# A change to a kernel

A Trainium2 kernel in raw Bass. Each change is traced through the code before it is run; then its result is given, and at the end why.

## The inputs

From the reference program:

~~~python
kernel_name = 'mk_seq_preln_d2_jaxref_r8_1d0784'
~~~

The reference program's inputs, by name, type and shape:

~~~text
L0_attn_x: float32 [2, 1024, 128]
L0_attn_Wq: float32 [128, 128]
L0_attn_Wk: float32 [128, 128]
L0_attn_Wv: float32 [128, 128]
L0_attn_Wo: float32 [128, 128]
L0_attn_W_gamma: float32 [16]
L0_attn_b_gamma: float32 [16]
L0_attn_W_lambda: float32 [16]
L0_attn_b_lambda: float32 [16]
L0_ffn_router_w: float32 [16, 128]
L0_ffn_bias: float32 [16]
L0_ffn_gate_w: float32 [16, 128, 128]
L0_ffn_up_w: float32 [16, 128, 128]
L0_ffn_down_w: float32 [16, 128, 128]
L0_ffn_sh_gate_w: float32 [128, 256]
L0_ffn_sh_up_w: float32 [128, 256]
L0_ffn_sh_down_w: float32 [256, 128]
L1_attn_A: float32 [128, 128]
L1_attn_B: float32 [128, 128]
L1_attn_C: float32 [128, 128]
L1_attn_gamma: float32 [128]
L1_attn_beta: float32 [128]
L1_ffn_q_w: float32 [128, 128]
L1_ffn_q_b: float32 [128]
L1_ffn_k_w: float32 [128, 64]
L1_ffn_k_b: float32 [64]
L1_ffn_v_w: float32 [128, 64]
L1_ffn_v_b: float32 [64]
L1_ffn_o_w: float32 [128, 128]
L1_ffn_o_b: float32 [128]
L1_ffn_router_w: float32 [128, 8]
L1_ffn_router_b: float32 [8]
L1_ffn_w1: float32 [8, 128, 256]
L1_ffn_b1: float32 [8, 256]
L1_ffn_w2: float32 [8, 256, 128]
L1_ffn_b2: float32 [8, 128]
~~~

## The kernel

This version passes the check below. Parts that the changes do not touch are left out, as marked.

~~~python
from contextlib import ExitStack
import concourse.bass as bass
from concourse import mybir
F32 = mybir.dt.float32
I32 = mybir.dt.int32
F16 = mybir.dt.float16
BF16 = mybir.dt.bfloat16
ALU = mybir.AluOpType
ACT = mybir.ActivationFunctionType
AX = mybir.AxisListType.X
B, T, D = 2, 1024, 128
P = 128
NT = B * T // P
TB = T // P
CH = 512
# ... lines 16 to 22 stand in the diff
HG = 4
NHG = H3 // HG
LN_EPS = 1e-5
ZSCALE = 64.0
RSQRT_SEED = float(0x5F3759DF)
class Chain:
    def __init__(self, eng, sem, base=0):
        self.eng, self.sem, self.base, self.n = eng, sem, base, 0
    def __call__(self, ins):
        self.n += 1
        ins.then_inc(self.sem, 1)
        self.eng.wait_ge(self.sem, self.base + self.n)
        return ins
# ... lines 36 to 40 left out
        link(nc.vector.scalar_tensor_tensor(out=t, in0=x, scalar=-0.5, in1=t, op0=ALU.mult, op1=ALU.mult))
        link(nc.vector.scalar_tensor_tensor(out=y, in0=t, scalar=1.5, in1=y, op0=ALU.add, op1=ALU.mult))
def ln_moments(nc, link, stats, small):
    mean, rstd, dif, cv = (small[:, k, :] for k in range(4))
    nc.vector.tensor_tensor(dif, stats[:, :, 1], stats[:, :, 4], ALU.subtract)
    nc.vector.tensor_tensor(mean, stats[:, :, 1], stats[:, :, 4], ALU.add)
    link(nc.vector.tensor_tensor(cv, stats[:, :, 2], stats[:, :, 5], ALU.add))
    nc.vector.tensor_scalar(mean, mean, 0.5, None, ALU.mult)
    nc.vector.tensor_scalar(cv, cv, 1.0 / D, LN_EPS, ALU.mult, ALU.add)
    link(nc.vector.tensor_tensor(dif, dif, dif, ALU.mult))
    link(nc.vector.scalar_tensor_tensor(out=cv, in0=dif, scalar=0.25, in1=cv, op0=ALU.mult, op1=ALU.add))
    rsqrt(nc, link, rstd, cv, dif)
def layer_norm(nc, link, dst, src, stats, small, done, n=NT):
    for i in range(n):
        ins = nc.vector.bn_stats(stats[:, i, :], src[:, i, :])
    link(ins)
    ln_moments(nc, link, stats, small)
# ... lines 58 to 63 stand in the diff
        def sb(name, shape, dt=F32):
            return ctx.enter_context(nc.sbuf_tensor(name, shape, dt))
        def sem(name):
            return ctx.enter_context(nc.semaphore(name))
        banks = ctx.enter_context(nc.psum_tensor("banks", [P, 8, 512], F32))
        ps = [banks[:, i, :] for i in range(8)]
        m = {
            "x": sb("x", [P, NT, D]), "xn": sb("xn", [P, NT, D]), "xT": sb("xT", [P, B * T]),
            "stats": sb("stats", [P, NT, 6]), "small": sb("small", [P, 4, NT]),
            "ident": sb("ident", [P, P]), "banks": banks,
        }
# ... lines 75 to 86 stand in the diff
        stored = sem("stored")
        with nc.Block() as block:
            @block.sync
            def _(sp):
                o = out.rearrange("b (i p) d -> p (b i) d", p=P)
                for c in range(NC):
                    sp.dma_start(o[:, 4 * c:4 * c + 4, :], m["x"][:, 4 * c:4 * c + 4, :]).then_inc(stored, 16)
                sp.wait_ge(stored, 16 * NC)
def scoped(nc, own):
    def sb(name, shape, dt=F32):
        return own.enter_context(nc.sbuf_tensor(name, shape, dt))
    def sem(name):
        return own.enter_context(nc.semaphore(name))
    return sb, sem
def gated_recurrence(nc, own, a, m, g, ps):
    sb, sem = scoped(nc, own)
    x, xn, xT, stats, small, ident = (m[k] for k in ("x", "xn", "xT", "stats", "small", "ident"))
# ... lines 104 to 106 left out
    par = sb("par", [P, 4, H1])
# ... lines 108 to 117 left out
    S = sb("S", [P, 2, T])
    qS = sb("qS", [P, 2, T])
    ld_w, ld_p, ld_o = sem("a_ld_w"), sem("a_ld_p"), sem("a_ld_o")
    dve, xn_done, xT_ps, xT_done = sem("a_dve"), sem("a_xn"), sem("a_xT_ps"), sem("a_xT")
    rep, proj, proj_out, kt_ps, ksq_done, s_done = (sem("a_" + n) for n in
                                                     ("rep", "proj", "proj_out", "kt", "ksq", "s"))
    z_done, th_done, gate_done, exp_ps, rho_out, u_done = (sem("a_" + n) for n in
                                                          ("z", "th", "gate", "exp", "rho", "u"))
    rho_spread, g_spread = sem("a_rho_spread"), sem("a_g_spread")
    k_ps, w_done, S_done, qS_done, o_ps = (sem("a_" + n) for n in ("kps", "w", "S", "qS", "o"))
    def spread(gate):
        return gate.rearrange("p i (h o) -> p (i h) o", o=1).broadcast_to([P, NT * H1, DK])
    with nc.Block() as block:
        @block.sync
        def _(sp):
            xin = a["x"].rearrange("b (i p) d -> p (b i) d", p=P)
            for c in range(NC):
                sp.dma_start(x[:, 4 * c:4 * c + 4, :], xin[:, 4 * c:4 * c + 4, :]).then_inc(g["ld_x"][c], 16)
# ... lines 136 to 182 left out
        def _(pe):
# ... lines 184 to 200 left out
            for c in range(NC):
# ... lines 202 to 207 left out
                for k in range(2):
                    for i in range(4):
                        mm = nc.tensor.transpose(ps[2 * (c % 2) + k][:, P * i:P * i + P],
# ... lines 211 to 217 left out
            def key_column(n):
                if n >= 2:
                    pe.wait_ge(w_done, n - 1)
                for h in range(2):
                    c = T * (n // DK) + CH * h
                    mm = nc.tensor.matmul(ps[2 * (n % 2) + h][:], wk_rep[:, n % DK, :], xT[:, c:c + CH],
# ... lines 224 to 226 left out
            for n in range(B * DK):
# ... lines 228 to 231 left out
                for i in range(TB):
                    mm = nc.tensor.matmul(ps[4 + 2 * b + i // 4][:, P * (i % 4):P * (i % 4) + P],
# ... lines 234 to 237 left out
        def _(ve):
# ... lines 239 to 258 left out
            for k in range(2):
                link(nc.vector.tensor_tensor(gat[:, k], s1[:], bc(2 * k), ALU.mult))
                ins = nc.vector.tensor_tensor(gat[:, k], gat[:, k], bc(2 * k + 1), ALU.add)
                if k == 0:
                    link(ins)
            ins.then_inc(z_done, 1)
            ve.wait_ge(th_done, 1)
# ... lines 266 to 272 left out
            for c in range(NC):
                ve.wait_ge(exp_ps, 2 * c + 2)
                cols = slice(CH * c, CH * c + CH)
                nc.vector.tensor_tensor(uT[:, cols], vT[:, cols], ps[2 * (c % 2) + 1][:], ALU.mult).then_inc(u_done, 1)
            ve.wait_ge(u_done, NC)
            ve.wait_ge(rho_out, NC)
            for n in range(B * DK):
                b = n // DK
                ve.wait_ge(k_ps, n + 1)
                for h in range(2):
                    ins = nc.vector.tensor_tensor(w[:, n % 2, CH * h:CH * h + CH],
                                                  uT[:, T * b + CH * h:T * b + CH * h + CH],
                                                  ps[2 * (n % 2) + h][:], ALU.mult)
                ins.then_inc(w_done, 1)
# ... lines 287 to 289 left out
                nc.vector.tensor_tensor_scan(S[:, n % 2, :], rhoE[:, T * b:T * b + T], w[:, n % 2, :], 0.0,
                                             ALU.mult, ALU.add).then_inc(S_done, 1)
            for b in range(B):
                ve.wait_ge(o_ps, DK * (b + 1))
                for h in range(2):
                    i = TB * b + 4 * h
                    xs = x[:, i:i + 4, :].rearrange("p i d -> p (i d)")
                    nc.vector.tensor_tensor(xs, xs, ps[4 + 2 * b + h][:], ALU.add)
def turn_tiles(nc, eng, ps, src, ident, ready, turned, first=0):
    for i in range(first, first + NT):
        eng.wait_ge(ready, i + 1)
        nc.tensor.transpose(ps[i // 4][:, P * (i % 4):P * (i % 4) + P], src[:, i, :], ident[:]).then_inc(turned, 1)
# ... lines 302 to 308 stand in the diff
    low_g = sb("b_low_g", [P, NG, NG])
    sc = sb("b_sc", [P, NT, E0])
    s = sb("b_s", [P, NT, E0])
    gs = sb("b_gs", [P, 6, NT, NG])
# ... lines 313 to 327 stand in the diff
            sp.dma_start(rw[:], a["router0"]).then_inc(ld_c, 16)
            sp.dma_start(bias[:], a["bias0"].rearrange("(o e) -> o e", o=1).broadcast_to([P, E0])).then_inc(ld_c, 16)
            sp.dma_start(low_e[:].rearrange("p i j -> p (i j)"),
# ... lines 331 to 344 stand in the diff
                act.wait_ge(xT_ps, 4 * c + 4)
                nc.scalar.copy(xT[:, CH * c:CH * c + CH], ps[c][:]).then_inc(xT_done, 1)
            act.wait_ge(logit, 1)
# ... lines 348 to 358 stand in the diff
            pe.wait_ge(ld_c, 64)
            pe.wait_ge(xT_done, NC)
            for i in range(NT):
# ... lines 362 to 393 stand in the diff
            nc.vector.memset(tot[:], 0.0).then_inc(hu_done, 2)
            nc.vector.memset(rk[:], 0.0).then_inc(acc_done, 2)
            layer_norm(nc, link, xn, x, stats, small, xn_done)
            ve.wait_ge(esig, 1)
            flat = lambda t: t.rearrange("p i e -> p (i e)")
            link(nc.vector.tensor_scalar(flat(sc[:]), flat(sc[:]), 1.0, None, ALU.add))
            link(nc.vector.reciprocal(flat(sc[:]), flat(sc[:])))
            link(nc.vector.tensor_tensor(s[:], sc[:], bias[:].rearrange("p (o e) -> p o e", o=1).broadcast_to([P, NT, E0]),
# ... lines 402 to 415 left out
            link(nc.vector.tensor_tensor(s_g, s_g, keep_e, ALU.mult))
            link(nc.vector.tensor_scalar(flat(keep), flat(keep), 1.0, None, ALU.subtract))
            link(nc.vector.tensor_tensor(s_g, s_g, keep_e, ALU.add))
            ranks(nc, link, rk[:], s[:], rank, low_e, E0)
            link(nc.vector.tensor_scalar(flat(rk[:]), flat(rk[:]), float(K0), None, ALU.is_lt))
            link(nc.vector.tensor_tensor(sc[:], sc[:], rk[:], ALU.mult))
            link(nc.vector.tensor_reduce(tot[:], sc[:], AX, ALU.add))
# ... lines 423 to 454 stand in the diff
    other = val.rearrange("p t (o j) -> p t o j", o=1).broadcast_to([P, NT, n, n])
    own = val.rearrange("p t (i o) -> p t i o", o=1).broadcast_to([P, NT, n, n])
    lower = low[:].rearrange("p (o i) j -> p o (i j)", o=1).broadcast_to([P, NT, n * n])
    nc.vector.tensor_tensor(gt, other, own, ALU.is_gt)
    link(nc.vector.tensor_tensor(eq, other, own, ALU.is_equal))
    link(nc.vector.tensor_tensor(scratch[:, 1, :, 0:n * n], scratch[:, 1, :, 0:n * n], lower, ALU.mult))
    link(nc.vector.tensor_tensor(gt, gt, eq, ALU.add))
    link(nc.vector.tensor_reduce(out, gt, AX, ALU.add))
# ... lines 463 to 470 stand in the diff
    gb = sb("c_gb", [P, 2, D])
    h1 = sb("c_h1", [P, RING, B], F16)
# ... lines 473 to 557 stand in the diff
            link(ins)
            ln_moments(nc, link, stats, small)
            for i in range(NT):
                ins = nc.vector.tensor_scalar(xn[:, i, :], ps[i // 4][:, P * (i % 4):P * (i % 4) + P],
                                              small[:, 0, i:i + 1], small[:, 1, i:i + 1], ALU.subtract, ALU.mult)
            link(ins)
            whole = lambda k: gb[:, k, :].rearrange("p (o e) -> p o e", o=1).broadcast_to([P, NT, D])
# ... lines 565 to 567 left out
def attention_experts(nc, own, a, m, g, ps):
    sb, sem = scoped(nc, own)
# ... lines 570 to 576 left out
GROUPS = B * NHG
UNITS = HG * TB
AHEAD = 4
PIECES = 4
PIECE = T // PIECES
TURN_AT = 6
MAX_AT = UNITS - 2
READ = 2 * PIECES
# ... lines 585 to 593 left out
def attention(nc, own, a, m, g, ps, mla):
    sb, sem = scoped(nc, own)
    x, xn, xT, stats, small, ident = (m[k] for k in ("x", "xn", "xT", "stats", "small", "ident"))
# ... lines 597 to 621 left out
    ld_c, dve, xn_done, xT_ps, xT_done = (sem("d_" + n) for n in ("ldc", "dve", "xn", "xT_ps", "xT"))
    qk_ps, qk_done, split, v_ps, v_done, hs_in = (sem("d_" + n) for n in ("qk_ps", "qk", "split", "v_ps", "v", "hs"))
    r_ps, r_out, km_done, qh_done, vs_done = (sem("d_" + n) for n in ("r_ps", "r_out", "km", "qh", "vs"))
    s_ps, s_max, m_done, qm_ps, qm_out = (sem("d_" + n) for n in ("s_ps", "smax", "m", "qm_ps", "qm_out"))
    e_ps, e_done, pv, ot_done, ot_ps, ao_done = (sem("d_" + n) for n in ("e_ps", "e", "pv", "ot", "ot_ps", "ao"))
# ... lines 627 to 640 left out
    with nc.Block() as block:
# ... lines 642 to 701 left out
        def _(pool):
# ... lines 703 to 705 left out
            nc.gpsimd.tensor_tensor(x[:], x[:], xn[:], ALU.add).then_inc(hs_in, 1)
            def one_head_rows(dst, side, n, done):
                for hh in range(HG):
                    src = rows[:, side, bass.ds(n, 1), :].rearrange("p o t -> p (o t)")
                    nc.gpsimd.tensor_tensor(dst[:, hh, :], src, col[:, 3 + hh:4 + hh].broadcast_to([P, T]), ALU.mult).then_inc(done, 1)
# ... lines 711 to 713 left out
            pool.wait_ge(ld_c, LOADS)
# ... lines 715 to 718 left out
            pool.wait_ge(v_done, B)
            pool.wait_ge(vs_done, 1)
            values_of(0, 0)
            def group(n, k, more):
                if more:
                    pool.wait_ge(s_ps, n * (2 * UNITS) + 2 * UNITS)
                    one_head_rows(qh[:, k], 0, n + 2, qh_done)
                pool.wait_ge(e_ps, n * UNITS + 1)
                one_head_rows(km[:, 1 - k], 1, n + 1, km_done)
                pool.wait_ge(pv, n * (TB * PIECES) + (READ + 1))
# ... lines 729 to 735 left out
        def _(pe):
            turn_tiles(nc, pe, ps, xn, ident, xn_done, xT_ps)
            pe.wait_ge(ld_c, LOADS)
            for c in range(NC):
                pe.wait_ge(xT_done, c + 1)
                nc.tensor.matmul(ps[4 + c][:], wqk[:], xT[:, CH * c:CH * c + CH], start=True, stop=True).then_inc(qk_ps, 1)
# ... lines 742 to 745 left out
            def spread(i):
                n, side, h = SPREADS[i]
                c = (n // NHG) * T + CH * h
                if i >= 6:
                    pe.wait_ge(r_out, i - 5)
                for k in range(PARTS):
                    if i < 4:
                        pe.wait_ge(split, PARTS * (c // CH) + k + 1)
# ... lines 754 to 774 stand in the diff
                for h in range(2):
                    nc.tensor.matmul(ps[h][:], idb[:], rows[:, 0, bass.ds(n, 1), CH * h:CH * h + CH].rearrange("p o t -> p (o t)"),
                                     start=True, stop=False, skip_group_check=True)
                    for i in range(4):
                        st = 4 * h + i
                        mm = nc.tensor.matmul(ps[h][:, P * i:P * i + P], mrow[:, st].rearrange("p h c -> p (h c)"), idb[:],
                                              start=False, stop=True, skip_group_check=True)
                    mm.then_inc(qm_ps, 1)
            def weights(n, k, u):
                tt, hh = u // HG, u % HG
                if not isinstance(n, int) or n or u >= 2:
                    pe.wait_ge(e_done, n * UNITS + (u - 1))
                for h in range(2):
                    mm = nc.tensor.matmul(ps[2 + 2 * (u % 2) + h][:], km[:, k, hh, P * tt:P * tt + P],
                                          qm[:, k, CH * h:CH * h + CH], start=True, stop=True)
                mm.then_inc(e_ps, 1)
            def values(n, k, v):
                tt, piece = v // PIECES, v % PIECES
                if piece == 0:
                    pe.wait_ge(e_done, n * UNITS + HG * (tt + 1))
                c = PIECE * piece
                for hh in range(HG):
                    mm = nc.tensor.matmul(ps[6 + c // CH][32 * hh:32 * hh + 32, c % CH:c % CH + PIECE], vs[:, k, tt, hh, :],
# ... lines 798 to 800 left out
                mm.then_inc(pv, 1)
            def turn_outputs(n, seen):
                pe.wait_ge(ot_done, n * 2 + 2)
                pe.wait_ge(s_max, seen)
                for i in range(TB):
                    mm = nc.tensor.transpose(ps[i // 4][:, P * (i % 4):P * (i % 4) + P], ot[:, P * i:P * i + P], ident[:])
                mm.then_inc(ot_ps, 1)
            def group(n, k, before, after):
                seen = lambda u: n * (2 * UNITS) + (2 * UNITS + 2 * (u + AHEAD))
                for u in range(UNITS):
# ... lines 811 to 817 stand in the diff
                        pe.wait_ge(vs_done, n + 2)
                    if u >= PIECES:
# ... lines 820 to 832 stand in the diff
                spread(i)
            pe.wait_ge(qh_done, HG)
            pe.wait_ge(v_done, B)
            done = 4
            for u in range(UNITS):
                scores(0, 0, u)
                while done < len(SPREADS) and done < 4 + (u + 1):
# ... lines 840 to 850 left out
            pe.wait_ge(ao_done, GROUPS - 1)
            turn_outputs(GROUPS - 1, GROUPS * 2 * UNITS)
            pe.wait_ge(ao_done, GROUPS)
            for i in range(NT):
                nc.tensor.transpose(ps[i // 4][0:LAT, P * (i % 4):P * (i % 4) + P], ao[:, i, :], ident[:]).then_inc(aoT_ps, 1)
            for c in range(NC):
                pe.wait_ge(aoT_done, c + 1)
                nc.tensor.matmul(ps[4 + c][:], wo[:], aoT[:, CH * c:CH * c + CH], start=True, stop=True).then_inc(mla_ps, 1)
        @block.vector
        def _(ve):
# ... lines 861 to 863 left out
            for c in range(NC):
# ... lines 865 to 871 left out
                if c == 0:
                    ve.wait_ge(ld_c, LOADS)
                    for b in range(B):
                        ve.wait_ge(v_ps, NT)
                        nc.vector.tensor_tensor(vall[:, NHG * b:NHG * b + NHG].rearrange("p g s h k -> p s g (h k)"),
                                                ps[b][:].rearrange("p (s g e) -> p s g e", s=TB, g=NHG),
                                                vb[:].rearrange("p (o g e) -> p o g e", o=1, g=NHG).broadcast_to([P, TB, NHG, HG * KPH]),
                                                ALU.add).then_inc(v_done, 1)
# ... lines 880 to 931 left out
    sb, sem = scoped(nc, own)
    x, ident = m["x"], m["ident"]
    wt = sb("e_wt", [P, 2, 4, D])
# ... lines 935 to 943 left out
    tot = sb("e_tot", [P, NT])
    combT = sb("e_combT", [E1, B * T])
    act_ = sb("e_act", [P, 2, 2, CH])
    ld_c, ld_w = sem("e_ld_c"), [sem("e_ld_w0"), sem("e_ld_w1")]
    b_cur = sem("e_b_cur")
    dve, logit, arg, ex_done, comb_done = (sem("e_" + n) for n in ("dve", "logit", "arg", "ex", "comb"))
    cT_ps, cT_done, b_ps, h_ps, act_done, y_ps, acc_done = (sem("e_" + n) for n in
                                                           ("cT_ps", "cT", "b_ps", "h", "act", "y", "acc"))
# ... lines 952 to 1006 left out
            def up(k, e, c):
                if k or c >= 2:
                    pe.wait_ge(act_done, e * (2 * NC) + 2 * (c - 1))
                for h in range(2):
                    nc.tensor.matmul(ps[2 * (c % 2) + h][:], wt[:, k, h, :], mla[:, CH * c:CH * c + CH],
                                     start=True, stop=True).then_inc(h_ps, 1)
            def down(k, e, c):
                pe.wait_ge(act_done, e * (2 * NC) + (2 * c + 2))
                pe.wait_ge(acc_done, e * NC + (c + 1))
                for i in range(4):
                    for h in range(2):
                        mm = nc.tensor.matmul(ps[4 + c % 2][:, P * i:P * i + P], act_[:, c % 2, h, P * i:P * i + P],
                                              wt[:, k, 2 + h, :], start=(h == 0), stop=(h == 1))
                mm.then_inc(y_ps, 1)
# ... lines 1021 to 1110 left out
~~~

## The check

Each version is built for the chip and then run in the instruction-level simulator with its race detector on. The run must end, and the outputs must be finite and agree with the reference within bounds. A version can fail by a data race, a semaphore race, a deadlock, NaN or inf, wrong values, a read of memory that it has not written, or a refusal by the build. The simulator fills memory that was never written with NaN and refuses most reads of bytes that still belong to an earlier tile.

## Change 1, to the kernel above

~~~diff
--- before.py
+++ after.py
@@ -16,7 +16,9 @@
 NC = B * T // CH
 H1, DK = 16, 8
 E0, NG, TKG, K0, NSH = 16, 4, 2, 4, 2
-W0 = E0 + NSH
+WR = 4
+SEG = 256
+SEGS = T // SEG
 H3, KPH = 16, 4
 LAT = H3 * KPH
 E1, TOPK = 8, 2
@@ -58,6 +60,9 @@
     for i in range(n):
         nc.vector.tensor_scalar(dst[:, i, :], src[:, i, :], small[:, 0, i:i + 1], small[:, 1, i:i + 1],
                                 ALU.subtract, ALU.mult).then_inc(done, 1)
+def seg_tiles(c):
+    n = SEG // P
+    return [b * TB + c * n + q for b in range(B) for q in range(n)]
 def build(nc, a, out, stage):
     ctx = ExitStack()
     with ctx:
@@ -75,12 +80,15 @@
         g = {"ld_x": [sem(f"ld_x{i}") for i in range(NC)], "ld_id": sem("ld_id")}
         with ExitStack() as own:
             gated_recurrence(nc, own, a, m, g, ps)
-        if stage >= 2:
-            with ExitStack() as own:
-                grouped_experts(nc, own, a, m, g, ps)
-        if stage >= 3:
-            with ExitStack() as own:
-                gelu_recurrence(nc, own, a, m, g, ps)
+        with ExitStack() as both:
+            m["wt"] = both.enter_context(nc.sbuf_tensor("wt", [P, WR, 3, D], F32))
+            m["comb"] = both.enter_context(nc.sbuf_tensor("comb", [P, NT, E0], F32))
+            if stage >= 2:
+                with ExitStack() as own:
+                    grouped_experts(nc, own, a, m, g, ps)
+            if stage >= 3:
+                with ExitStack() as own:
+                    gelu_recurrence(nc, own, a, m, g, ps)
         if stage >= 4:
             with ExitStack() as own:
                 attention_experts(nc, own, a, m, g, ps)
@@ -302,7 +310,8 @@
 def grouped_experts(nc, own, a, m, g, ps):
     sb, sem = scoped(nc, own)
     x, xn, xT, stats, small, ident = (m[k] for k in ("x", "xn", "xT", "stats", "small", "ident"))
-    wt = sb("b_wt", [P, 2, 3, D])
+    wt, comb = m["wt"], m["comb"]
+    wsh = sb("b_wsh", [P, NSH, 3, D])
     rw = sb("b_rw", [P, E0])
     bias = sb("b_bias", [P, E0])
     low_e = sb("b_low_e", [P, E0, E0])
@@ -313,15 +322,15 @@
     rank = sb("b_rank", [P, 2, NT, E0 * E0])
     rk = sb("b_rk", [P, NT, E0])
     tot = sb("b_tot", [P, NT])
-    comb = sb("b_comb", [P, NT, W0])
     th = sb("b_th", [P, 2, CH])
-    act_ = sb("b_act", [P, 4, CH])
-    ld_c, ld_w = sem("b_ld_c"), [sem("b_ld_w0"), sem("b_ld_w1")]
+    act_ = sb("b_act", [P, 2, CH])
+    ld_c, ld_s, ld_w = sem("b_ld_c"), sem("b_ld_s"), [sem(f"b_ld_w{j}") for j in range(WR)]
     dve, xn_done, xT_ps, xT_done = sem("b_dve"), sem("b_xn"), sem("b_xT_ps"), sem("b_xT")
     logit, esig = sem("b_logit"), sem("b_esig")
-    h_ps, u_ps, th_done, hu_done, h_free, y_ps, acc_done = (sem("b_" + n) for n in
-                                                          ("h", "u", "th", "hu", "hfree", "y", "acc"))
+    h_ps, u_ps, th_done, hu_done, y_ps, acc_done = (sem("b_" + n) for n in ("h", "u", "th", "hu", "y", "acc"))
     gtmp = sem("b_gtmp")
+    SHARED = NSH * NC
+    first = xT[:].rearrange("p (b t) -> p b t", b=B)[:, :, 0:SEG]
     with nc.Block() as block:
         @block.sync
         def _(sp):
@@ -331,14 +340,16 @@
                          a["low_e"].rearrange("(o e) -> o e", o=1).broadcast_to([P, E0 * E0])).then_inc(ld_c, 16)
             sp.dma_start(low_g[:].rearrange("p i j -> p (i j)"),
                          a["low_g"].rearrange("(o e) -> o e", o=1).broadcast_to([P, NG * NG])).then_inc(ld_c, 16)
-            w = a["moe0"].rearrange("(f k) r c -> k f r c", k=2)
-            for k in range(2):
-                sp.dma_start(wt[:, k].rearrange("p m c -> p (m c)"), w[k, 0]).then_inc(ld_w[k], 16)
-            with nc.sync.Fori(1, W0 // 2) as f:
-                for k in range(2):
-                    sp.wait_ge(y_ps, f * (2 * NC) + (k - 1) * NC)
-                    sp.dma_start(wt[:, k].rearrange("p m c -> p (m c)"),
-                                 w[k, bass.ds(f, 1)].rearrange("o r c -> r (o c)")).then_inc(ld_w[k], 16)
+            for k in range(NSH):
+                sp.dma_start(wsh[:, k].rearrange("p m c -> p (m c)"), a["moe0"][E0 + k]).then_inc(ld_s, 16)
+            w = a["moe0"][0:E0].rearrange("(f k) r c -> k f r c", k=WR)
+            for j in range(WR):
+                sp.dma_start(wt[:, j].rearrange("p m c -> p (m c)"), w[j, 0]).then_inc(ld_w[j], 16)
+            with nc.sync.Fori(1, E0 // WR) as f:
+                for j in range(WR):
+                    sp.wait_ge(y_ps, f * WR + (SHARED - WR + j + 1))
+                    sp.dma_start(wt[:, j].rearrange("p m c -> p (m c)"),
+                                 w[j, bass.ds(f, 1)].rearrange("o r c -> r (o c)")).then_inc(ld_w[j], 16)
         @block.scalar
         def _(act):
             for c in range(NC):
@@ -348,11 +359,13 @@
             nc.scalar.activation(sc[:].rearrange("p i e -> p (i e)"), ps[4][:, 0:NT * E0], ACT.Exp,
                                  scale=-1.0).then_inc(esig, 1)
             nc.scalar.preload_act_table(ACT.Tanh)
-            with nc.scalar.Fori(0, W0) as e:
-                for c in range(NC):
-                    act.wait_ge(h_ps, e * NC + (c + 1))
-                    act.wait_ge(hu_done, e * NC + (c + 1))
-                    nc.scalar.activation(th[:, c % 2, :], ps[c % 2][:], ACT.Tanh, scale=0.5).then_inc(th_done, 1)
+            def half_tanh(n, k):
+                act.wait_ge(h_ps, n + 1)
+                act.wait_ge(hu_done, n + 1)
+                nc.scalar.activation(th[:, k, :], ps[k][:], ACT.Tanh, scale=0.5).then_inc(th_done, 1)
+            with nc.scalar.Fori(0, (SHARED + E0) // 2) as f:
+                for k in range(2):
+                    half_tanh(f * 2 + k, k)
         @block.tensor
         def _(pe):
             turn_tiles(nc, pe, ps, xn, ident, xn_done, xT_ps)
@@ -362,32 +375,38 @@
                 mm = nc.tensor.matmul(ps[4][:, E0 * i:E0 * i + E0], xT[:, P * i:P * i + P], rw[:], start=True, stop=True)
             mm.then_inc(logit, 1)
             pe.wait_ge(esig, 1)
-            def up(k, e, c):
-                pe.wait_ge(hu_done, e * NC + (c + 1))
-                nc.tensor.matmul(ps[c % 2][:], wt[:, k, 0, :], xT[:, CH * c:CH * c + CH], start=True,
-                                 stop=True).then_inc(h_ps, 1)
-                nc.tensor.matmul(ps[2 + c % 2][:], wt[:, k, 1, :], xT[:, CH * c:CH * c + CH], start=True,
-                                 stop=True).then_inc(u_ps, 1)
-            def down(k, e, c):
-                pe.wait_ge(hu_done, e * NC + (c + 3))
-                pe.wait_ge(acc_done, e * NC + (c + 1))
+            def up(n, k, w, cols):
+                pe.wait_ge(hu_done, n + 1)
+                nc.tensor.matmul(ps[k][:], w[:, 0, :], cols, start=True, stop=True).then_inc(h_ps, 1)
+                nc.tensor.matmul(ps[2 + k][:], w[:, 1, :], cols, start=True, stop=True).then_inc(u_ps, 1)
+            def down(n, k, w):
+                pe.wait_ge(hu_done, n + 3)
+                pe.wait_ge(acc_done, n + 1)
                 for i in range(4):
-                    mm = nc.tensor.matmul(ps[4 + c % 2][:, P * i:P * i + P], act_[:, c, P * i:P * i + P],
-                                          wt[:, k, 2, :], start=True, stop=True)
+                    mm = nc.tensor.matmul(ps[4 + k][:, P * i:P * i + P], act_[:, k, P * i:P * i + P],
+                                          w[:, 2, :], start=True, stop=True)
                 mm.then_inc(y_ps, 1)
-                return mm
-            with nc.tensor.Fori(0, W0 // 2) as f:
-                for k in range(2):
-                    e = f * 2 + k
-                    pe.wait_ge(ld_w[k], f * 16 + 16)
-                    up(k, e, 0)
-                    up(k, e, 1)
-                    down(k, e, 0)
-                    up(k, e, 2)
-                    down(k, e, 1)
-                    up(k, e, 3)
-                    down(k, e, 2)
-                    down(k, e, 3)
+            pe.wait_ge(ld_s, 16 * NSH)
+            for n in range(SHARED):
+                c = n % NC
+                up(n, n % 2, wsh[:, n // NC], xT[:, CH * c:CH * c + CH])
+                if n:
+                    down(n - 1, 1 - n % 2, wsh[:, (n - 1) // NC])
+            pe.wait_ge(ld_w[0], 16)
+            up(SHARED, 0, wt[:, 0], first)
+            down(SHARED - 1, 1, wsh[:, NSH - 1])
+            with nc.tensor.Fori(0, E0 // WR - 1) as f:
+                for j in range(WR):
+                    nxt = (j + 1) % WR
+                    pe.wait_ge(ld_w[nxt], f * 16 + (16 if j + 1 < WR else 32))
+                    up(f * WR + (SHARED + j + 1), (j + 1) % 2, wt[:, nxt], first)
+                    down(f * WR + (SHARED + j), j % 2, wt[:, j])
+            for j in range(WR):
+                n = SHARED + E0 - WR + j
+                if j + 1 < WR:
+                    pe.wait_ge(ld_w[j + 1], 16 * (E0 // WR))
+                    up(n + 1, (j + 1) % 2, wt[:, j + 1], first)
+                down(n, j % 2, wt[:, j])
         @block.vector
         def _(ve):
             link = Chain(ve, dve)
@@ -423,32 +442,39 @@
             link(nc.vector.tensor_scalar(tot[:], tot[:], 1e-20, None, ALU.add))
             link(nc.vector.reciprocal(tot[:], tot[:]))
             link(nc.vector.tensor_scalar(tot[:], tot[:], 1.25, None, ALU.mult))
-            nc.vector.tensor_tensor(comb[:, :, 0:E0], sc[:],
-                                    tot[:].rearrange("p (i o) -> p i o", o=1).broadcast_to([P, NT, E0]), ALU.mult)
-            link(nc.vector.memset(comb[:, :, E0:W0], 0.5))
-            def silu(e, c):
-                ve.wait_ge(th_done, e * NC + (c + 1))
-                nc.vector.scalar_tensor_tensor(out=act_[:, c, :], in0=th[:, c % 2, :], scalar=1.0, in1=ps[c % 2][:],
+            link(nc.vector.tensor_tensor(comb[:], sc[:], tot[:].rearrange("p (i o) -> p i o", o=1).broadcast_to([P, NT, E0]),
+                                         ALU.mult))
+            def silu(n, k):
+                ve.wait_ge(th_done, n + 1)
+                nc.vector.scalar_tensor_tensor(out=act_[:, k, :], in0=th[:, k, :], scalar=1.0, in1=ps[k][:],
                                                op0=ALU.add, op1=ALU.mult).then_inc(gtmp, 1)
-                ve.wait_ge(u_ps, e * NC + (c + 1))
-                ve.wait_ge(gtmp, e * NC + (c + 1))
-                nc.vector.tensor_tensor(act_[:, c, :], act_[:, c, :], ps[2 + c % 2][:], ALU.mult).then_inc(hu_done, 1)
-            def accumulate(e, c):
-                ve.wait_ge(y_ps, e * NC + (c + 1))
-                for i in range(4 * c, 4 * c + 4):
-                    ins = nc.vector.scalar_tensor_tensor(out=x[:, i, :], in0=ps[4 + c % 2][:, P * (i % 4):P * (i % 4) + P],
-                                                         scalar=comb[:, i, bass.ds(e, 1)], in1=x[:, i, :],
-                                                         op0=ALU.mult, op1=ALU.add)
+                ve.wait_ge(u_ps, n + 1)
+                ve.wait_ge(gtmp, n + 1)
+                nc.vector.tensor_tensor(act_[:, k, :], act_[:, k, :], ps[2 + k][:], ALU.mult).then_inc(hu_done, 1)
+            def accumulate(n, k, tiles, weight):
+                ve.wait_ge(y_ps, n + 1)
+                ve.wait_ge(acc_done, n + 2)
+                for q, i in enumerate(tiles):
+                    ins = nc.vector.scalar_tensor_tensor(out=x[:, i, :], in0=ps[4 + k][:, P * q:P * q + P],
+                                                         scalar=weight(i), in1=x[:, i, :], op0=ALU.mult, op1=ALU.add)
                 ins.then_inc(acc_done, 1)
-            with nc.vector.Fori(0, W0) as e:
-                silu(e, 0)
-                silu(e, 1)
-                accumulate(e, 0)
-                silu(e, 2)
-                accumulate(e, 1)
-                silu(e, 3)
-                accumulate(e, 2)
-                accumulate(e, 3)
+            def shared(n):
+                accumulate(n, n % 2, range(4 * (n % NC), 4 * (n % NC) + 4), lambda i: 0.5)
+            def expert(n, k, e):
+                accumulate(n, k, seg_tiles(0), lambda i: comb[:, i, bass.ds(e, 1)])
+            silu(0, 0)
+            for n in range(1, SHARED):
+                silu(n, n % 2)
+                shared(n - 1)
+            silu(SHARED, 0)
+            shared(SHARED - 1)
+            with nc.vector.Fori(0, E0 // 2 - 1) as f:
+                for k in range(2):
+                    silu(f * 2 + (SHARED + 1 + k), 1 - k)
+                    expert(f * 2 + (SHARED + k), k, f * 2 + k)
+            silu(SHARED + E0 - 1, 1)
+            expert(SHARED + E0 - 2, 0, E0 - 2)
+            expert(SHARED + E0 - 1, 1, E0 - 1)
 def ranks(nc, link, out, val, scratch, low, n):
     gt = scratch[:, 0, :, 0:n * n].rearrange("p t (i j) -> p t i j", j=n)
     eq = scratch[:, 1, :, 0:n * n].rearrange("p t (i j) -> p t i j", j=n)
@@ -463,8 +489,12 @@
 def gelu_recurrence(nc, own, a, m, g, ps):
     sb, sem = scoped(nc, own)
     x, xn, xT, stats, small, ident = (m[k] for k in ("x", "xn", "xT", "stats", "small", "ident"))
+    wt, comb = m["wt"], m["comb"]
     HALF = 32
     RING = 2 * HALF
+    SLOT = RING // WR
+    ROUNDS = SEG // RING
+    GATE, TANH, UP, GATED, HIDDEN, DOWN, ADD = 0, 2, 4, 4, 8, 10, 12
     wABC = sb("c_w", [P, 3, D])
     A12 = sb("c_A12", [P, 2, D], F16)
     A1f = sb("c_A1f", [P, D])
@@ -473,85 +503,202 @@
     h2 = sb("c_h2", [P, RING, B], F16)
     hf = sb("c_hf", [P, RING, B])
     hall = sb("c_hall", [P, B, T])
-    ld_w, dve, xn_done, xT_ps, xT_done = (sem("c_" + n) for n in ("ldw", "dve", "xn", "xT_ps", "xT"))
+    xc = sb("c_xc", [P, 4, D])
+    cc = sb("c_cc", [P, 4, E0])
+    nx = sb("c_nx", [P, 4, D])
+    nxT = sb("c_nxT", [P, B, SEG])
+    stats4 = sb("c_stats4", [P, 4, 6])
+    small4 = sb("c_small4", [P, 4, 4])
+    th = sb("c_th", [P, 4, P])
+    hid = sb("c_hid", [P, 4, P])
+    ld_a, ld_w = sem("c_lda"), [sem(f"c_ld_w{j}") for j in range(WR)]
+    dve, nx_done, nxT_ps, nxT_done, xc_in = (sem("c_" + n) for n in ("dve", "nx", "nxT_ps", "nxT", "xc"))
     zero, split, h1_done, hf_done, h2_done, z_ps, kept = (sem("c_" + n) for n in
                                                          ("zero", "split", "h1", "hf", "h2", "z", "kept"))
-    y_ps, nrm, out_done = sem("c_y"), sem("c_nrm"), sem("c_out")
-    xs = xT[:].rearrange("p (b t) -> p t b", b=B)
+    gate_ps, up_ps, down_ps, th_done, gated, hid_done, added = (sem("c_" + n) for n in
+                                                               ("gate", "up", "down", "th", "gated", "hid", "added"))
+    y_ps, nrm = sem("c_y"), sem("c_nrm")
+    xv = x[:].rearrange("p (b c q) d -> p c b q d", b=B, q=SEG // P)
+    cv = comb[:].rearrange("p (b c q) e -> p c b q e", b=B, q=SEG // P)
+    pairs = lambda t: t[:].rearrange("p (b q) d -> p b q d", b=B)
+    def chunks(engine, body):
+        with engine.Fori(0, SEGS - 1) as c:
+            body(c, True)
+        body(SEGS - 1, False)
     with nc.Block() as block:
         @block.sync
         def _(sp):
             for k, name in enumerate(("AT", "BT", "CT")):
-                sp.dma_start(wABC[:, k, :], a[name]).then_inc(ld_w, 16)
+                sp.dma_start(wABC[:, k, :], a[name]).then_inc(ld_a, 16)
             for k, name in enumerate(("gamma", "beta")):
-                sp.dma_start(gb[:, k, :], a[name].rearrange("(o e) -> o e", o=1).broadcast_to([P, D])).then_inc(ld_w, 16)
+                sp.dma_start(gb[:, k, :], a[name].rearrange("(o e) -> o e", o=1).broadcast_to([P, D])).then_inc(ld_a, 16)
+            w = a["moe0"][0:E0].rearrange("(f k) r c -> k f r c", k=WR)
+            with nc.sync.Fori(0, SEGS - 1) as c:
+                with nc.sync.Fori(0, E0 // WR) as f:
+                    for j in range(WR):
+                        sp.wait_ge(down_ps, c * (4 * E0) + f * (4 * WR) + 4 * (j + 1))
+                        sp.dma_start(wt[:, j].rearrange("p m c -> p (m c)"),
+                                     w[j, bass.ds(f, 1)].rearrange("o r c -> r (o c)")).then_inc(ld_w[j], 16)
         @block.scalar
         def _(act):
-            for c in range(NC):
-                act.wait_ge(xT_ps, 4 * c + 4)
-                nc.scalar.copy(xT[:, CH * c:CH * c + CH], ps[c][:]).then_inc(xT_done, 1)
             nc.scalar.preload_act_table(ACT.Gelu)
-            with nc.scalar.Fori(0, T // RING) as r:
-                for s in range(RING):
-                    if s % HALF == 0:
-                        act.wait_ge(kept, r * 2 + (s // HALF + 1))
-                    z = ps[4 + 2 * (s // HALF) + s % 2][:, B * (s % HALF // 2):B * (s % HALF // 2) + B]
-                    act.wait_ge(z_ps, r * RING + (s + 1))
-                    nc.scalar.activation(h1[:, s, :], z, ACT.Gelu, scale=1.0 / ZSCALE).then_inc(h1_done, 1)
-                    nc.scalar.activation(hf[:, s, :], z, ACT.Gelu, scale=1.0 / ZSCALE).then_inc(hf_done, 1)
+            def chunk(c, beside):
+                act.wait_ge(nxT_ps, c + 1)
+                nc.scalar.copy(nxT[:].rearrange("p b t -> p (b t)"), ps[0][:]).then_inc(nxT_done, 1)
+                with nc.scalar.Fori(0, ROUNDS) as r:
+                    steps = c * SEG + r * RING
+                    tiles = c * (4 * E0) + r * (4 * WR)
+                    for s in range(RING):
+                        if s % HALF == 0:
+                            act.wait_ge(kept, c * (2 * ROUNDS) + r * 2 + (s // HALF + 1))
+                        z = ps[4 + 2 * (s // HALF) + s % 2][:, B * (s % HALF // 2):B * (s % HALF // 2) + B]
+                        act.wait_ge(z_ps, steps + (s + 1))
+                        nc.scalar.activation(h1[:, s, :], z, ACT.Gelu, scale=1.0 / ZSCALE).then_inc(h1_done, 1)
+                        nc.scalar.activation(hf[:, s, :], z, ACT.Gelu, scale=1.0 / ZSCALE).then_inc(hf_done, 1)
+                        i = s % SLOT - TANH
+                        if beside and 0 <= i < 4:
+                            act.wait_ge(gate_ps, tiles + (4 * (s // SLOT) + 2 * (i // 2) + 2))
+                            nc.scalar.activation(th[:, i, :], ps[i // 2][:, P * (i % 2):P * (i % 2) + P], ACT.Tanh,
+                                                 scale=0.5).then_inc(th_done, 1)
+            chunks(nc.scalar, chunk)
         @block.gpsimd
         def _(pool):
             nc.gpsimd.memset(hall[:, 0, 0:2], 0.0).then_inc(kept, 2)
-            with nc.gpsimd.Fori(0, T // RING) as r:
-                for k in range(2):
-                    pool.wait_ge(hf_done, r * RING + HALF * (k + 1))
-                    nc.gpsimd.tensor_copy(hall[:, :, bass.ds(r * RING + k * HALF, HALF)],
-                                          hf[:, HALF * k:HALF * k + HALF, :].rearrange("p t b -> p b t")).then_inc(kept, 1)
+            def chunk(c, beside):
+                if beside:
+                    pool.wait_ge(nx_done, c * 4 + 4)
+                    if c:
+                        pool.wait_ge(xc_in, 3 * c)
+                    nc.gpsimd.tensor_copy(pairs(xc), xv[:, c + 1]).then_inc(xc_in, 1)
+                    nc.gpsimd.tensor_copy(pairs(cc), cv[:, c + 1]).then_inc(xc_in, 1)
+                with nc.gpsimd.Fori(0, ROUNDS) as r:
+                    for k in range(2):
+                        pool.wait_ge(hf_done, c * SEG + r * RING + HALF * (k + 1))
+                        nc.gpsimd.tensor_copy(hall[:, :, bass.ds(c * SEG + r * RING + k * HALF, HALF)],
+                                              hf[:, HALF * k:HALF * k + HALF, :].rearrange("p t b -> p b t")).then_inc(kept, 1)
+                if beside:
+                    pool.wait_ge(added, c * (4 * E0) + (4 * E0 + 4))
+                    nc.gpsimd.tensor_copy(xv[:, c + 1], pairs(xc)).then_inc(xc_in, 1)
+            for c in range(SEGS):
+                chunk(c, c < SEGS - 1)
         @block.tensor
         def _(pe):
-            turn_tiles(nc, pe, ps, xn, ident, xn_done, xT_ps)
-            pe.wait_ge(xT_done, NC)
             pe.wait_ge(zero, 2)
             pe.wait_ge(split, 1)
             def inputs(k, par, t0):
-                nc.tensor.matmul(ps[4 + 2 * k + par][:, 0:HALF], wABC[:, 1, :], xs[:, bass.ds(t0, HALF // 2, step=2), :],
+                nc.tensor.matmul(ps[4 + 2 * k + par][:, 0:HALF], wABC[:, 1, :],
+                                 nxT[:].rearrange("p b t -> p t b")[:, bass.ds(t0, HALF // 2, step=2), :],
                                  start=True, stop=True, skip_group_check=True)
-            with nc.tensor.Fori(0, T // RING) as r:
-                inputs(0, 0, r * RING)
-                inputs(0, 1, r * RING + 1)
-                for s in range(RING):
-                    prev = (s - 1) % RING
-                    z = ps[4 + 2 * (s // HALF) + s % 2][:, B * (s % HALF // 2):B * (s % HALF // 2) + B]
-                    pe.wait_ge(h1_done, r * RING + (s + 1))
-                    nc.tensor.matmul(z, A12[:, 1, :], h1[:, prev, :], start=False, stop=True, skip_group_check=True)
-                    nc.tensor.matmul(z, A12[:, 0, :], h1[:, prev, :], start=False, stop=True, skip_group_check=True)
-                    pe.wait_ge(h2_done, r * RING + (s + 1))
-                    nc.tensor.matmul(z, A12[:, 0, :], h2[:, prev, :], start=False, stop=True,
-                                     skip_group_check=True).then_inc(z_ps, 1)
-                    if s in (4, 5):
-                        inputs(1, s % 2, r * RING + (HALF + s % 2))
+            def beside_step(s, c, r, tiles):
+                j, w = s // SLOT, s % SLOT
+                before = tiles + 4 * j
+                if GATE <= w < GATE + 4 or UP <= w < UP + 4:
+                    up = w >= UP
+                    i = w % 4
+                    if w == GATE:
+                        pe.wait_ge(ld_w[j], c * (16 * (E0 // WR)) + r * 16 + 16)
+                        pe.wait_ge(added, before + 4)
+                    t = c * SEG + ((i // 2) * T + SEG + P * (i % 2))
+                    nc.tensor.matmul(ps[2 * up + i // 2][:, P * (i % 2):P * (i % 2) + P], wt[:, j, int(up), :],
+                                     xT[:, bass.ds(t, P)], start=True, stop=True).then_inc(up_ps if up else gate_ps, 1)
+                elif DOWN <= w < DOWN + 4:
+                    i = w - DOWN
+                    pe.wait_ge(hid_done, before + (2 * (i // 2) + 2))
+                    nc.tensor.matmul(ps[i // 2][:, P * (i % 2):P * (i % 2) + P], hid[:, i, :], wt[:, j, 2, :],
+                                     start=True, stop=True).then_inc(down_ps, 1)
+            def chunk(c, beside):
+                for i in range(4):
+                    pe.wait_ge(nx_done, c * 4 + (i + 1))
+                    mm = nc.tensor.transpose(ps[0][:, P * i:P * i + P], nx[:, i, :], ident[:])
+                mm.then_inc(nxT_ps, 1)
+                with nc.tensor.Fori(0, ROUNDS) as r:
+                    steps = c * SEG + r * RING
+                    tiles = c * (4 * E0) + r * (4 * WR)
+                    pe.wait_ge(nxT_done, c + 1)
+                    inputs(0, 0, r * RING)
+                    inputs(0, 1, r * RING + 1)
+                    for s in range(RING):
+                        prev = (s - 1) % RING
+                        z = ps[4 + 2 * (s // HALF) + s % 2][:, B * (s % HALF // 2):B * (s % HALF // 2) + B]
+                        pe.wait_ge(h1_done, steps + (s + 1))
+                        nc.tensor.matmul(z, A12[:, 1, :], h1[:, prev, :], start=False, stop=True, skip_group_check=True)
+                        nc.tensor.matmul(z, A12[:, 0, :], h1[:, prev, :], start=False, stop=True, skip_group_check=True)
+                        pe.wait_ge(h2_done, steps + (s + 1))
+                        nc.tensor.matmul(z, A12[:, 0, :], h2[:, prev, :], start=False, stop=True,
+                                         skip_group_check=True).then_inc(z_ps, 1)
+                        if beside:
+                            beside_step(s, c, r, tiles)
+                        if s in (SLOT - 2, SLOT - 1):
+                            inputs(1, s % 2, r * RING + (HALF + s % 2))
+            chunks(nc.tensor, chunk)
+            pe.wait_ge(kept, T // HALF + 2)
             for i in range(NT):
-                if i == 0:
-                    pe.wait_ge(kept, T // HALF + 2)
                 hp = hall[:].rearrange("p b t -> p (b t)")[:, P * i:P * i + P]
                 nc.tensor.matmul(ps[i // 4][:, P * (i % 4):P * (i % 4) + P], hp, wABC[:, 2, :],
                                  start=True, stop=True).then_inc(y_ps, 1)
         @block.vector
         def _(ve):
-            link = Chain(ve, dve)
+            NORM = 15
             nc.vector.memset(h1[:, RING - 1, :], 0.0).then_inc(h1_done, 1)
             nc.vector.memset(h2[:, RING - 1, :], 0.0).then_inc(h2_done, 1)
             nc.vector.memset(hf[:, RING - 1, :], 0.0).then_inc(zero, 2)
-            layer_norm(nc, link, xn, x, stats, small, xn_done)
-            ve.wait_ge(ld_w, 80)
+            nc.vector.memset(th[:], 0.0).then_inc(down_ps, 4)
+            nc.vector.memset(hid[:], 0.0).then_inc(added, 4)
+            def norm(n, link, tiles):
+                for i in range(4):
+                    ins = nc.vector.bn_stats(stats4[:, i, :], tiles[i])
+                link(ins)
+                ln_moments(nc, link, stats4, small4)
+                for i in range(4):
+                    nc.vector.tensor_scalar(nx[:, i, :], tiles[i], small4[:, 0, i:i + 1], small4[:, 1, i:i + 1],
+                                            ALU.subtract, ALU.mult).then_inc(nx_done, 1)
+                assert link.n == NORM
+            norm(0, Chain(ve, dve), [x[:, i, :] for i in seg_tiles(0)])
+            link = Chain(ve, dve, NORM)
+            ve.wait_ge(ld_a, 80)
             link(nc.vector.tensor_scalar(wABC[:, 0:2], wABC[:, 0:2], ZSCALE, None, ALU.mult))
             link(nc.vector.tensor_copy(A12[:, 0, :], wABC[:, 0, :]))
             link(nc.vector.tensor_copy(A1f[:], A12[:, 0, :]))
             nc.vector.tensor_tensor(A12[:, 1, :], wABC[:, 0, :], A1f[:], ALU.subtract).then_inc(split, 1)
-            with nc.vector.Fori(0, T // RING) as r:
-                for s in range(RING):
-                    ve.wait_ge(hf_done, r * RING + (s + 1))
-                    nc.vector.tensor_tensor(h2[:, s, :], hf[:, s, :], h1[:, s, :], ALU.subtract).then_inc(h2_done, 1)
+            LINKS = NORM + link.n
+            def beside_step(s, c, r, tiles):
+                j, w = s // SLOT, s % SLOT
+                before = tiles + 4 * j
+                if GATED <= w < GATED + 4:
+                    i = w - GATED
+                    ve.wait_ge(th_done, before + (2 * (i // 2) + 2))
+                    nc.vector.scalar_tensor_tensor(out=hid[:, i, :], in0=th[:, i, :], scalar=1.0,
+                                                   in1=ps[i // 2][:, P * (i % 2):P * (i % 2) + P],
+                                                   op0=ALU.add, op1=ALU.mult).then_inc(gated, 1)
+                elif HIDDEN <= w < HIDDEN + 4:
+                    i = w - HIDDEN
+                    ve.wait_ge(up_ps, before + (2 * (i // 2) + 2))
+                    ve.wait_ge(gated, before + (i + 1))
+                    nc.vector.tensor_tensor(hid[:, i, :], hid[:, i, :], ps[2 + i // 2][:, P * (i % 2):P * (i % 2) + P],
+                                            ALU.mult).then_inc(hid_done, 1)
+                elif ADD <= w < ADD + 4:
+                    i = w - ADD
+                    if s == ADD:
+                        ve.wait_ge(xc_in, c * 3 + 2)
+                    ve.wait_ge(down_ps, before + (2 * (i // 2) + 6))
+                    nc.vector.scalar_tensor_tensor(out=xc[:, i, :], in0=ps[i // 2][:, P * (i % 2):P * (i % 2) + P],
+                                                   scalar=cc[:, i, bass.ds(r * WR + j, 1)], in1=xc[:, i, :],
+                                                   op0=ALU.mult, op1=ALU.add).then_inc(added, 1)
+            def chunk(c, beside):
+                with nc.vector.Fori(0, ROUNDS) as r:
+                    steps = c * SEG + r * RING
+                    tiles = c * (4 * E0) + r * (4 * WR)
+                    for s in range(RING):
+                        ve.wait_ge(hf_done, steps + (s + 1))
+                        nc.vector.tensor_tensor(h2[:, s, :], hf[:, s, :], h1[:, s, :], ALU.subtract).then_inc(h2_done, 1)
+                        if beside:
+                            beside_step(s, c, r, tiles)
+                if beside:
+                    ve.wait_ge(added, c * (4 * E0) + (4 * E0 + 4))
+                    norm(c + 1, Chain(ve, dve, c * NORM + LINKS), [xc[:, i, :] for i in range(4)])
+            chunks(nc.vector, chunk)
+            link = Chain(ve, dve, LINKS + (SEGS - 1) * NORM)
+            ve.wait_ge(xc_in, 3 * (SEGS - 1))
             for i in range(NT):
                 ve.wait_ge(y_ps, i + 1 if i % 4 else i + 4)
                 ins = nc.vector.bn_stats(stats[:, i, :], ps[i // 4][:, P * (i % 4):P * (i % 4) + P])
@@ -754,21 +901,21 @@
                     mm = nc.tensor.matmul(bank_of(i)[:], sel[:, n % NHG, side, k, :], part[:, k, c:c + CH],
                                           start=(k == 0), stop=(k == PARTS - 1))
                 mm.then_inc(r_ps, 1)
-            def scores(n, k, u):
-                for h in range(2):
+            def scores(n, k, u, halves=(0, 1)):
+                for h in halves:
                     if not isinstance(n, int) or n or u:
                         pe.wait_ge(s_max, n * (2 * UNITS) + (2 * u + h - 1))
                     nc.tensor.matmul(ps[h][:], qh[:, k, u % HG, P * (u // HG):P * (u // HG) + P],
                                      rows[:, 1, bass.ds(n, 1), CH * h:CH * h + CH].rearrange("p o t -> p (o t)"),
                                      start=True, stop=True).then_inc(s_ps, 1)
-            def scores_after(n, k, u, after):
+            def scores_after(n, k, u, after, h):
                 if u + AHEAD < UNITS:
                     if after >= 1:
-                        scores(n + 1, 1 - k, u + AHEAD)
+                        scores(n + 1, 1 - k, u + AHEAD, (h,))
                 elif after >= 2:
-                    if u + AHEAD == UNITS:
+                    if u + AHEAD == UNITS and h == 0:
                         pe.wait_ge(qh_done, n * HG + 3 * HG)
-                    scores(n + 2, k, u + AHEAD - UNITS)
+                    scores(n + 2, k, u + AHEAD - UNITS, (h,))
             def q_and_max(n, seen):
                 pe.wait_ge(m_done, n + 1)
                 pe.wait_ge(s_max, seen)
@@ -811,7 +958,20 @@
                     if u == 0:
                         pe.wait_ge(qm_out, n * 2 + 2)
                         pe.wait_ge(km_done, n * HG + HG)
+                    if before and u == TURN_AT:
+                        turn_outputs(n - 1, seen(u) if after else GROUPS * 2 * UNITS)
+                    if not (before and u == TURN_AT) and not (after and u == MAX_AT + 1):
+                        scores_after(n, k, u, after, 0)
                     weights(n, k, u)
+                    if before and u == TURN_AT:
+                        pe.wait_ge(ao_done, n)
+                        scores_after(n, k, u, after, 0)
+                    if after and u == MAX_AT + 1:
+                        pe.wait_ge(qm_out, n * 2 + 4)
+                        scores_after(n, k, u, after, 0)
+                        scores_after(n, k, u, after, 1)
+                    else:
+                        scores_after(n, k, u, after, 1)
                     if before and u < PIECES:
                         values(n - 1, 1 - k, UNITS - PIECES + u)
                     if u == PIECES:
@@ -820,13 +980,6 @@
                         if before and u in (PIECES, PIECES + 2):
                             pe.wait_ge(ot_done, n * 2 - 1 + (u - PIECES) // 2)
                         values(n, k, u - PIECES)
-                    if before and u == TURN_AT:
-                        turn_outputs(n - 1, seen(u) if after else GROUPS * 2 * UNITS)
-                    if before and u == TURN_AT and after:
-                        pe.wait_ge(ao_done, n)
-                    if u == MAX_AT + 1 and after:
-                        pe.wait_ge(qm_out, n * 2 + 4)
-                    scores_after(n, k, u, after)
                     if u == MAX_AT and after:
                         q_and_max(n + 1, seen(u + 1) if after == 2 else GROUPS * 2 * UNITS)
             for i in range(4):
~~~

### Trace

1. Hunks in order.
- Constants: `W0` goes; WR=4, SEG=256, SEGS=4.
- `seg_tiles(0)` = [0,1,8,9].
- `build`: `wt` [P,4,3,D] and `comb` [P,16,16] span stages 2 and 3.
- Stage 2: new `wsh`, `ld_s`, four `ld_w`; `act_` has 2 slots; steps n=0..7 are shared experts, n=8..23 routed experts on `first`; banks k, 2+k, 4+k.
- Stage 3: new `xc`, `cc`, `nx`, `nxT`, `th`, `hid`; banks 0..3 serve experts beside the recurrence; `xn_done`, `out_done` go.
- Attention: `scores` split by half; `turn_outputs` and the `ao_done`, `qm_out` waits move.

2. Stage 2 weights. SP refills slot j in trip f after `y_ps >= 4f+j+5`. The previous user is step 4f+4+j, whose `down` brings `y_ps` to 4f+5+j; the counts match. PE at f=0, j=3 waits `ld_w[0] >= 32`, which needs `y_ps >= 9`; `down(8)` was issued at j=0, so no cycle. The tail waits 64, four loads per slot. `ld_s >= 32` is the full count of both loads.

3. Parities. Vector, f=0: `silu(9,1)`, `expert(8,0,0)`, `silu(10,0)`, `expert(9,1,1)`. f=6 ends at `silu(22)`, `expert(21,1,13)`; the tail covers 23, 22, 23. PE uses `(j+1) % 2` for step 4f+9+j. ACT runs 12×2 = 24 steps. Slot = n%2 on all three engines.

4. Can `silu(n)` overwrite `act_[:, k]` while `down(n-2)` reads it? `accumulate(n-2)` stands before it on VectorE with `ve.wait_ge(y_ps, n + 1)`, here n-1, the completion of `down(n-2)`. Closed. Consecutive experts now update the same x tiles; `ve.wait_ge(acc_done, n + 2)`, with the preset 2, waits for step n-1. `first` is [P,2,256], 512 columns ordered as tiles 0,1,8,9.

5. Stage 3 loads. `down_ps` is preset to 4 by the `th` memset. Expert e = 16c+4f+j loads after `down_ps >= 4e+4`: e=0 needs the preset only, e=1 needs 8 (expert 0 finished), e=47 needs 192. All earlier readers of the slot are then complete. PE waits `ld_w[j] >= 64c+16r+16`; ROUNDS=4=E0//WR, so f=r and `cc` column `r * WR + j` matches. PSUM downs follow the preset through DMA and `ld_w`, so the wait at 4 has one source.

6. One slot, SLOT=16, `before`=4e.
- w=0..3: gates into banks 0,0,1,1, after `added >= before+4` (preset 4, so all earlier adds).
- ACT w=2..5 waits `gate_ps` +2,+2,+4,+4: a bank is read only after both its writes.
- VectorE w=4..7 waits `th_done` +2,+2,+4,+4, so ACT has left that bank.
- w=4..7: ups into banks 2,2,3,3; VectorE w=8..11 waits `up_ps` likewise, and `gated >= before+i+1`.
- Downs at w=10..13 overwrite banks 0,1 after `hid_done` +2/+4, which follow the gated reads.
- Adds at w=12..15 wait `down_ps` +6/+8, that is preset plus 2/4.
The Trainium skill, PSUM — Partial Sum Buffer, states that two engines on one bank and quadrant collide even on disjoint columns or as two readers; these paired waits respect that. It also states that a first matmul clears bits and not data, so the neighbouring half survives `start=True`.

7. Cycle with the recurrence? Each wait targets a step with smaller w: ACT w=2 needs PE w=1, PE w=10 needs VectorE w=9, VectorE w=14 needs PE w=13, which needs h2 of step 12. PE w=0 needs the add at w=15 of the previous slot, reachable after `hf_done` of that step. All dependencies point backwards.

8. WAR on `th`, `hid`, `xc` between experts: next gate waits `added`; adds wait `down_ps`; downs wait `hid_done`. The chain covers all three, and the two memsets come first through the presets.

9. Pool staging. `xc_in` counts 3 per chunk. Chunk 0: copies after `nx_done >= 4`, VectorE waits 2 at s=12. Write-back waits `added >= 68`; chunk 2 waits 196 = 4+192. Chunk 1 overwrites `xc` after `nx_done >= 8` (norm read it) and `xc_in >= 3` (write-back read it). The tail waits 9 before x is used. Tile i=(b,q) of segment c+1 matches `t = c*SEG + (i//2)*T + SEG + P*(i%2)`. `xT` is still stage 2's, since stage 3 no longer writes it. Both copies are SBUF to SBUF, legal for GpSimd.

10. Chunk start. Transposes into bank 0 wait `nx_done`, which follows `ve.wait_ge(added, ...)`, so the adds have left bank 0. ACT overwrites `nxT` after `nxT_ps`; the earlier `inputs` matmuls precede that transpose, and the Trainium skill, TensorE: Matmul & The Clock Gate, states that matmuls end in program order. Gates follow `nxT_done`. `inputs(1, ...)` at s=14,15 writes banks 6,7, last read at step 63 of the previous round, covered by `h2_done`. `kept` runs 8 per chunk; 34 at the end.

11. `dve` bases: 15, LINKS=18, then 18+15c, final 63; consistent if `link.n == NORM`. The printed links give 4; the other 11 lie in `rsqrt`, lines 36 to 40, left out. Lines 565 to 567 are also left out; no printed line uses the removed `out_done`. Whether Gelu and Tanh share a table set, the Trainium skill does not say.

12. Space: stage 2 nets about +2 KiB; stage 3 adds under 20 KiB; no limit is near.

13. Attention. Score order stays h=0, h=1 per unit, so `s_ps` and `s_max` counts are unchanged. At u=6, `turn_outputs` waits `seen(6)`, the scores issued through u=5; both halves follow `pe.wait_ge(ao_done, n)`. At u=31 both follow `qm_out >= 2n+4`. At u=30 `q_and_max` waits `seen(31)` after both halves. At u=28 `qh_done` precedes h=0. The `ao_done` wait now also runs in the last group, asking 7, the value the tail asks too. Moved earlier: `ot_done >= 2n` now precedes `weights(6)`, and `ao_done`, `qm_out` precede that unit's `values`. A hang needs their producers queued behind those; the producer lines are left out.

14. Weighing. No printed line shows a race, cycle, unwritten read or wrong index. Open points rest on unseen lines: the NORM assertion, the attention producers, the table handling. The riskiest new access is the down matmul overwriting banks 0,1, closed by `pe.wait_ge(hid_done, before + (2 * (i // 2) + 2))`. The version is expected to pass; a build refusal or an attention hang are the residual risks.

Verdict before the run: it passes the check (chance of passing: 64 in 100).

### Result

The version passed the check.

## Why change 1 passed

A near version failed with a data race:

~~~text
RaceCondition: Single-core race (core 0)
WRITE(c_xc) without proper synchronization with prior op READ(c_xc) which is Pool instruction #41, but this WRITE is only synchronized with Pool instructions through #38.
Prior Instruction I-2228 :  PL TensorCopy wait:S[c_added]>=68 out=[dt.float32@x_set+256:[[2048, 128], [1024, 2], [1, 256]]] in=[dt.float32@c_xc_set:[[512, 128], [1, 512]]]  update:S[c_xc]++1
Current Instruction I-2230 :  PL TensorCopy wait:S[c_nx]>=8 out=[dt.float32@c_xc_set:[[512, 128], [1, 512]]] in=[dt.float32@x_set+512:[[2048, 128], [1024, 2], [1, 256]]]  update:S[c_xc]++1
~~~

From that version to this one:

~~~diff
--- before.py
+++ after.py
@@ -568,4 +568,6 @@
                 if beside:
                     pool.wait_ge(nx_done, c * 4 + 4)
+                    if c:
+                        pool.wait_ge(xc_in, 3 * c)
                     nc.gpsimd.tensor_copy(pairs(xc), xv[:, c + 1]).then_inc(xc_in, 1)
                     nc.gpsimd.tensor_copy(pairs(cc), cv[:, c + 1]).then_inc(xc_in, 1)
~~~

The near version broke at `xc`, which GpSimd reuses for chunks 0 to 2. Chunk c ends with `tensor_copy(xv[:, c + 1], pairs(xc))`, which reads `xc`. After chunks 0 and 1, the next Pool copy refills it with `tensor_copy(pairs(xc), xv[:, c + 1])`, where `c` is now the next chunk.

The near version's message names this pair. I-2228 is the write-back of chunk 0 (`added >= 68`, x offset 256). I-2230 is the refill of chunk 1 (`nx_done >= 8`, offset 512). `nx_done >= 8` shows only that VectorE's `norm` has read `xc`. That `norm` waits on `added >= 68`, as the write-back does, so the two run side by side.

`pool.wait_ge(xc_in, 3 * c)` closes the gap. Each of these chunks increments `xc_in` three times (the `xc` copy, the `cc` copy, the write-back), so 3 and 6 are reached only when the write-back has completed.

The deciding rule comes from the message: an overwrite by a Pool copy needs a wait that covers the earlier read, or an explicit drain, even on the same Pool queue. The Trainium skill, GPSIMD Engine Reference, is narrower. It warns of a Pool instruction reading partitions that another Q7 core wrote just before. Here both copies keep every partition on its own core, so harm on the chip without the wait is not established (not run).

The trace in hindsight. Step 9 decided it, naming both guards on the refill of `xc`: `nx_done >= 8` and `xc_in >= 3`. Step 14 ranked the down matmul riskiest; the near version failed on `xc`.

Step 10 is imprecise in "banks 6,7, last read at step 63", which holds for the pair: bank 6 is last read at step 62, bank 7 at step 63. The `h2_done` cover still holds.

Step 11 is false in "The printed links give 4" and in placing the rest in "lines 36 to 40, left out": lines 41 and 42 are printed and hold two more `link` calls, those of `rsqrt`. How often they run is set in the left-out lines.

Steps 11 and 13 rested on left-out lines. The pass settles, for the build and the simulator, that `link.n == NORM` holds, that `out_done` is not needed, that the moved attention waits do not hang, and that mixing Gelu and Tanh gives values within bounds.

To carry over. Where a change reuses one staging buffer across chunks, list every reader of the old contents, including a write-back on the refilling engine itself. Check that a wait ahead of the refill, or an explicit drain, covers each reader's completion.
